# A change to a kernel

A Trainium2 kernel in Tile for eight cores. Each change is traced through the code before it is run; then its result is given, and at the end why.

## The inputs

From the reference program:

~~~python
kernel_name = 'mk_seq_postln_d1_jaxref_r4_73cf97'
~~~

The reference program's inputs, by name, type and shape, before any split over the cores:

~~~text
L0_attn_hidden_states: bfloat16 [2, 1024, 512]
L0_attn_Wq: bfloat16 [512, 2048]
L0_attn_Wk: bfloat16 [512, 2048]
L0_attn_Wv: bfloat16 [512, 2048]
L0_attn_Wo: bfloat16 [2048, 512]
L0_ffn_w_router: bfloat16 [512]
L0_ffn_wq: bfloat16 [512, 2048]
L0_ffn_bq: bfloat16 [2048]
L0_ffn_wk: bfloat16 [512, 1024]
L0_ffn_bk: bfloat16 [1024]
L0_ffn_wv: bfloat16 [512, 1024]
L0_ffn_bv: bfloat16 [1024]
L0_ffn_wo: bfloat16 [2048, 512]
L0_ffn_w_gate: bfloat16 [512, 2048]
L0_ffn_w_up: bfloat16 [512, 2048]
L0_ffn_w_down: bfloat16 [2048, 512]
L0_ffn_ln1_w: bfloat16 [512]
L0_ffn_ln2_w: bfloat16 [512]
~~~

## The kernel

This version passes the check below. Parts that the changes do not touch are left out, as marked.

~~~python
# ... lines 1 to 4 stand in the diff
BF = mybir.dt.bfloat16
F16 = mybir.dt.float16
F32 = mybir.dt.float32
U32 = mybir.dt.uint32
ACT = mybir.ActivationFunctionType
ALU = mybir.AluOpType
AX = mybir.AxisListType
ALL = ("core_a", "core_b", "hbm")
def input_shard_spec():
    return {
        "L0_attn_Wq": (None, ALL),
# ... lines 16 to 24 left out
def _tables():
    pos = np.arange(1024, dtype=np.float32)
    inv = (1.0 / 10000.0 ** (np.arange(0, 128, 2, dtype=np.float32) / np.float32(128))).astype(np.float32)
    ang = (pos[:, None] * inv[None, :]).astype(np.float32)
# ... lines 29 to 36 left out
def kernel(tc, ins, outs):
    import ml_dtypes
    nc = tc.nc
    out = outs[0]
    x = ins["L0_attn_hidden_states"]
    G8 = [list(range(8))]
    SC = 128.0 ** -0.5
# ... lines 44 to 48 left out
    eyeb_d = nc.inline_tensor(eye.astype(ml_dtypes.bfloat16), name="eye_bf")
# ... lines 50 to 53 left out
    corner[64:, 0, :] = -1e30
    corner[:64, 1, :] = -1e30
# ... lines 56 to 59 left out
    selm_d = nc.inline_tensor(selm, name="selm")
    nc.scalar.preload_act_table_set("natural_log_exp_and_others")
    with tc.sbuf_pool(name="w", bufs=1) as wp, tc.psum_pool(name="ps", bufs=2) as pp:
        pid = nc.sync.partition_id()
        def load(shape, dt, name, src, eng=None):
            t = wp.tile(shape, dt, name=name)
            (eng or nc.sync).dma_start(out=t[:], in_=src)
            return t
        eyeb = load([128, 128], BF, "eyeb", eyeb_d[:, :], nc.scalar)
        xx = wp.tile([128, 8192], BF, name="xx", tag="big")
        x0 = xx[:, 0:4096].rearrange("p (t d) -> p t d", d=512)
        xT0 = xx[:, 4096:8192].rearrange("p (k t) -> p k t", t=1024)
        x0v = x[0, :, :].rearrange("(t p) d -> p t d", p=128)
        nc.sync.dma_start(out=x0[:, 0:2, :], in_=x0v[:, 0:2, :])
        wqkv = [wp.tile([128, 4, 256], BF, name=f"w{nm}_sb") for nm in "qkv"]
        def loadw(i, eng):
# ... lines 76 to 86 stand in the diff
        cst = load([128, 256], F16, "cst", cs_d[bass.ds(pid, 1), :, :].rearrange("a p d -> (a p) d"))
        tok = load([128, 2], F16, "tok", tok_d[bass.ds(pid, 1), :, :].rearrange("a p d -> (a p) d"))
        wo_sb = wp.tile([128, 16, 512], BF, name="wo_sb")
        thr = load([128, 8, 128], BF, "thr", thr_d[bass.ds(pid, 1), :, :, :].rearrange("a p r d -> (a p) r d"))
        eyef = load([128, 128], F32, "eyef", eyef_d[:, :])
        iota = load([128, 128], F32, "iota", iota_d[:, :])
        selt = load([128, 2, 128], F16, "selt", selm_d[:, :, :])
        wr = load([128, 512], BF, "wr", ins["L0_ffn_w_router"][:].partition_broadcast(128))
        ln_bf = wp.tile([128, 2, 4], BF, name="ln_bf")
        nc.sync.dma_start(out=ln_bf[:, 0, :], in_=ins["L0_ffn_ln1_w"].rearrange("(k p) -> p k", p=128))
        nc.sync.dma_start(out=ln_bf[:, 1, :], in_=ins["L0_ffn_ln2_w"].rearrange("(k p) -> p k", p=128))
        fin_w = wp.tile([128, 4, 512], BF, name="fin_w", tag="t4")
        nc.sync.dma_start(out=fin_w[:, :, 0:256], in_=ins["L0_ffn_wq"].rearrange("(k p) n -> p k n", p=128))
        nc.sync.dma_start(out=fin_w[:, :, 256:384], in_=ins["L0_ffn_wk"].rearrange("(k p) n -> p k n", p=128))
        nc.sync.dma_start(out=fin_w[:, :, 384:512], in_=ins["L0_ffn_wv"].rearrange("(k p) n -> p k n", p=128))
        bias_r = wp.tile([1, 384], BF, name="bias_r")
        nc.sync.dma_start(out=bias_r[:, 0:256], in_=ins["L0_ffn_bq"][:].unsqueeze(0))
        nc.sync.dma_start(out=bias_r[:, 256:384], in_=ins["L0_ffn_bk"][:].unsqueeze(0))
        bv_bf = wp.tile([128, 1], BF, name="bv_bf")
        nc.sync.dma_start(out=bv_bf[:], in_=ins["L0_ffn_bv"].rearrange("(h p) -> p h", p=128))
        fwo_sb = wp.tile([128, 16, 512], BF, name="fwo_sb")
        wg_sb = wp.tile([128, 4, 2048], BF, name="wg_sb")
        wd_sb = wp.tile([128, 16, 512], BF, name="wd_sb")
        def pieces(dst, nm, pat):
            src = ins[nm].rearrange(pat, p=128)
# ... lines 112 to 118 stand in the diff
                inst.ins.name,
                mybir.DependencyInfo(mybir.DependencyClass.Sync, mybir.DependencyReason.DATA),
                reason="bulk transfers leave the queues free for the exchanges",
            )
        def load_after(inst, n):
            for _ in range(n):
                dst, src = bulk.pop(0)
                wait_for(nc.sync.dma_start(out=dst, in_=src), inst)
        def behind(inst, prev):
            if prev is not None:
                tc.add_manual_dep(
                    inst.ins,
                    prev.ins.name,
                    mybir.DependencyInfo(mybir.DependencyClass.NoSync, mybir.DependencyReason.DATA),
                    reason="issue order",
# ... lines 134 to 149 left out
        bv_f = wp.tile([128, 1], F32, name="bv_f")
        nc.gpsimd.tensor_copy(bv_f[:], bv_bf[:])
        w7 = wp.tile([128, 4, 896], F16, name="w7")
        lnq = wp.tile([128, 4], F32, name="lnq")
        nc.gpsimd.tensor_scalar_mul(lnq[:], ln_f[:, 0, :], SC)
        for k in range(4):
            nc.gpsimd.tensor_scalar_mul(w7[:, k, 0:256], fin_w[:, k, 0:256], lnq[:, k : k + 1])
            nc.gpsimd.tensor_scalar_mul(w7[:, k, 256:384], fin_w[:, k, 256:384], ln_f[:, 0, k : k + 1])
            nc.gpsimd.tensor_scalar_mul(w7[:, k, 768:896], fin_w[:, k, 384:512], ln_f[:, 0, k : k + 1])
        for k in range(4):
            src = w7[:, k, 0:384].rearrange("p (i u f) -> p i u f", i=3, u=2)
            dst = w7[:, k, 384:768].rearrange("p (i u f) -> p i u f", i=3, u=2)
            nc.gpsimd.tensor_scalar_mul(dst[:, :, 0, :], src[:, :, 1, :], -1.0)
            nc.gpsimd.tensor_copy(dst[:, :, 1, :], src[:, :, 0, :])
        brow = wp.tile([128, 768], F16, name="brow")
        nc.gpsimd.memset(brow[:], 0.0)
        nc.gpsimd.tensor_scalar_mul(brow[0:1, 0:256], bias_r[:, 0:256], SC)
        nc.gpsimd.tensor_copy(brow[0:1, 256:384], bias_r[:, 256:384])
        bs = brow[0:1, 0:384].rearrange("p (i u f) -> p i u f", i=3, u=2)
        bd = brow[0:1, 384:768].rearrange("p (i u f) -> p i u f", i=3, u=2)
# ... lines 170 to 173 left out
        rh = [[wp.tile([128, 8, 128], F16, name=f"rh{b}{h}") for h in range(2)] for b in range(2)]
        sall = [wp.tile([128, 8, 1], F32, name=f"sall{b}") for b in range(2)]
        rx = [wp.tile([128, 8, 112], F16, name=f"rx{b}") for b in range(2)]
        hall = [wp.tile([128, 8, 112], F16, name=f"hall{b}") for b in range(2)]
        ra = wp.tile([128, 2, 8, 32], F16, name="ra")
        tall = [wp.tile([128, 8, 512], BF, name=f"tall{b}") for b in range(2)]
        fin_all = wp.tile([128, 2, 512], BF, name="fin_all")
        idx_all = wp.tile([128, 2], F32, name="idx_all")
        def ps(tag, shape, dt=F32):
            return pp.tile(shape, dt, name=f"ps_{tag}", tag=tag)
        shared = [xT1[:], fin_all[:], idx_all[:], ra[:]]
        for b in range(2):
# ... lines 186 to 191 stand in the diff
                sent = cc.last_trigger
                cc.wait_inc(s, n, acquire=[dst])
                return sent
            def allgather(dst, src, pat="R p f -> S p R f", **kw):
                return exchange(dst, src, repeat=pat, **kw)
            def alltoall(dst, src):
                return exchange(dst, src, rearrange="R p S f -> S p R f")
            def xpose(t):
                pt = ps("A" if t % 2 else "B", [128, 4, 128], BF)
                for k in range(4):
                    nc.tensor.transpose(pt[:, k, :], x0[:, t, k * 128 : (k + 1) * 128], eyeb[:])
                if t % 2:
                    nc.scalar.activation(xT0[:, :, t * 128 : (t + 1) * 128], pt[:], ACT.Copy)
                else:
                    nc.vector.tensor_copy(xT0[:, :, t * 128 : (t + 1) * 128], pt[:])
            QT = [[wp.tile([128, 1024], F16, name=f"QT{b}{h}", tag=f"QT{h}") for h in range(2)] for b in range(2)]
            KT = [[wp.tile([128, 1024], F16, name=f"KT{b}{h}", tag=f"KT{h}") for h in range(2)] for b in range(2)]
            V = [wp.tile([128, 8, 256], F16, name=f"V{b}") for b in range(2)]
# ... lines 210 to 213 left out
            def proj(dst, w_sb, b, h, scale, c, gate=None):
                pq = ps("A", [128, 512])
                for k in range(4):
                    m = nc.tensor.matmul(pq[:], w_sb[:, k, h * 128 : (h + 1) * 128], xcols(b, k, 4 * c, 4 * c + 4), start=(k == 0), stop=(k == 3))
                    if k == 0:
                        behind(m, gate)
                nc.scalar.activation(dst[:, c * 512 : (c + 1) * 512], pq[:], ACT.Copy, scale=scale)
            def projV(b, t2, gate=None):
                pv = ps("A", [128, 2, 256])
                for u in range(2):
                    for k in range(4):
                        t = 2 * t2 + u
                        m = nc.tensor.matmul(pv[:, u, :], xcols(b, k, t, t + 1), wqkv[2][:, k, :], start=(k == 0), stop=(k == 3))
                        if u == 0 and k == 0:
                            behind(m, gate)
# ... lines 229 to 247 stand in the diff
                    elif i == 0:
# ... lines 249 to 295 stand in the diff
            xsT = wp.tile([128, 4, 2, 16], F32, name="xsT")
            hown = wp.tile([128, 2, 112], F16, name="hown")
            qk1 = [wp.tile([128, 3, 128], F16, name=f"qk1{b}") for b in range(2)]
            qk2 = [wp.tile([128, 3, 128], F16, name=f"qk2{b}") for b in range(2)]
            ks0 = wp.tile([128, 128], F16, name="ks0")
            fv = [wp.tile([128, 128], F16, name=f"fv{b}") for b in range(2)]
            Y = [None, None]
            def wo_part(b, h, gate=None):
                if h == 0:
                    Y[b] = ps("A", [128, 512])
                    nc.tensor.matmul(Y[b][:], eyeb[:], xr[:, b, :], start=True, stop=False)
                for g in range(8):
                    m = nc.tensor.matmul(Y[b][:], rh[b][h][:, g, :], wo_sb[:, 2 * g + h, :], start=False, stop=(h == 1 and g == 7))
                    if g == 0:
                        behind(m, gate)
                return m
            def score(b):
                y = Y[b]
                st = wp.tile([128, 6], F32, name="st")
                mv = wp.tile([128, 2], F32, name="mv")
                yw = wp.tile([128, 1], F32, name="yw")
                junk = wp.tile([128, 512], BF, name="junk")
                nc.vector.bn_stats(st[:], y[:])
                nc.vector.bn_aggr(mv[:], st[:])
                rstd = wp.tile([128, 1], F32, name="rstd")
                nc.scalar.activation(rstd[:], mv[:, 1:2], ACT.Ln, bias=eps5[:])
                nc.scalar.activation(rstd[:], rstd[:], ACT.Exp, scale=-0.5)
                nc.vector.scalar_tensor_tensor(junk[:], y[:], 1.0, wr[:], ALU.mult, ALU.mult, accum_out=yw[:])
                t0 = wp.tile([128, 1], F32, name="t0")
                nc.vector.tensor_scalar(t0[:], mv[:, 0:1], wsum[:], yw[:], ALU.mult, ALU.subtract)
                nc.vector.scalar_tensor_tensor(sc[b][:], t0[:], -1.0, rstd[:], ALU.mult, ALU.mult)
                allgather(sall[b][:], sc[b][:])
                nmr = wp.tile([128, 1], F32, name="nmr")
                nc.vector.scalar_tensor_tensor(nmr[:], mv[:, 0:1], -1.0, rstd[:], ALU.mult, ALU.mult)
                nc.scalar.activation(z[b][:], y[:], ACT.Identity, bias=nmr[:], scale=rstd[:])
                nc.vector.tensor_copy(ext[:, b, 1:2], sc[b][:])
                nc.vector.tensor_sub(ext[:, b, 2:3], sc[b][:], ext[:, b, 1:2])
                nc.vector.tensor_scalar(cr[b][:], mv[:, 1:2], rstd[:], rstd[:], ALU.mult, ALU.mult)
                nc.scalar.activation(cr[b][:], cr[b][:], ACT.Ln, bias=eps5[:], scale=4.0)
                nc.scalar.activation(cr[b][:], cr[b][:], ACT.Exp, scale=-0.5)
            def spread_rows(b):
                to = wp.tile([128, 512], BF, name="to", tag=f"to{b}")
                nc.vector.tensor_scalar(to[:], z[b][:], cr[b][:], 2.0, ALU.mult, ALU.mult)
                return allgather(tall[b][:], to[:])
# ... lines 340 to 344 left out
            def own_row(b):
                dg = wp.tile([128, 128], F32, name="dg")
                nc.vector.tensor_scalar_mul(dg[:], eyef[:], sc[b][:])
                srow = ps("A", [128, 128])
                nc.tensor.matmul(srow[:], ones_f[:], dg[:], start=True, stop=True)
                nc.scalar.activation(srs[b][:], srow[:], ACT.Copy)
            def compare(b, r0, r1):
                if b not in t4s:
                    t4s[b] = wp.tile([128, 2048], F16, name="t4", tag="t4")
                gm = t4s[b][:, 0:1024].rearrange("p (r i) -> p r i", i=128)
                for r in range(r0, r1):
                    nc.vector.scalar_tensor_tensor(gm[:, r, :], srs[b][:], sall[b][:, r, :], thr[:, r, :], ALU.subtract, ALU.is_lt)
            sel = wp.tile([128, 128], F16, name="sel")
            def rank(b):
                gm = t4s[b][:, 0:1024].rearrange("p (r i) -> p r i", i=128)
                rk = ps("A", [128, 1])
                for r in range(8):
                    nc.tensor.matmul(rk[:], gm[:, r, :], ones_h[:], start=(r == 0), stop=(r == 7))
                rks = wp.tile([128, 1], F32, name="rks")
                nc.vector.tensor_copy(rks[:], rk[:])
                nc.vector.tensor_scalar(sel[:], iota[:], rks[:], None, ALU.is_equal)
            def gather(b):
                gx = t4s[b][:, 1024:1920].rearrange("p (s k c) -> p s k c", s=8, k=7)
                for k0, k1 in ((0, 3), (3, 7)):
                    g = ps("A", [128, 4, 128])
                    for k in range(k0, k1):
                        if k < 4:
                            lhs = z[b][:, k * 128 : (k + 1) * 128]
                        elif k < 6:
                            lhs = cst[:, (k - 4) * 128 : (k - 3) * 128]
                        else:
                            lhs = ext[:, b, :]
                        nc.tensor.matmul(g[:, k - k0, :], lhs, sel[:], start=True, stop=True)
                    gv = g[:, 0 : k1 - k0, :].rearrange("p k (s c) -> p s k c", c=16)
                    if k0 == 0:
                        nc.vector.tensor_copy(gx[:, :, k0:k1, :], gv)
                    else:
                        nc.scalar.activation(gx[:, :, k0:k1, :], gv, ACT.Copy)
                return alltoall(rx[b][:], gx.rearrange("p s k c -> p s (k c)"))
            def own_slots(b, gate=None):
                xs = ps("A", [128, 112])
                for r in range(8):
                    m = nc.tensor.matmul(xs[:], eyeh[:], rx[b][:, r, :], start=(r == 0), stop=(r == 7))
                    if r == 0:
                        behind(m, gate)
                nc.vector.tensor_copy(hown[:, b, :], xs[:])
                sent = allgather(hall[b][:], hown[:, b, :])
                nc.scalar.activation(xsT[:, :, b, :], xs[:, 0:64].rearrange("p (k c) -> p k c", c=16), ACT.Copy)
                return sent
            mk = [wp.tile([128, 128], BF, name=f"mk{b}") for b in range(2)]
            def slot_qkv(b):
# ... lines 396 to 423 stand in the diff
                    H[:, :, 64:96].rearrange("p r (j c) -> p j r c", c=16),
# ... lines 425 to 469 stand in the diff
                    tp = ps("T", [128, 256], F16)
                    for c in range(b + 1):
# ... lines 472 to 494 stand in the diff
            xT1o = wp.tile([128, 512], BF, name="xT1o", tag="to0")
# ... lines 496 to 584 stand in the diff
            for k in range(4):
                for hh in range(16):
                    m = nc.tensor.matmul(xo[:, k], fwo_sb[:, hh, k * 128 : (k + 1) * 128], ra[:, :, hh // 2, (hh % 2) * 16 : (hh % 2 + 1) * 16], start=(hh == 0), stop=(hh == 15))
            for b in range(2):
                store_rows(b, m)
            xof = xo[:].rearrange("p k b c -> p k (b c)")
            x1 = wp.tile([128, 4, 32], F32, name="x1")
            nc.vector.tensor_add(x1[:], xof, xsf)
            h2 = wp.tile([128, 4, 32], F16, name="h2")
            nc.vector.tensor_mul(h2[:], x1[:], ln_f[:, 1, :].unsqueeze(2).broadcast_to([128, 4, 32]))
            sq2 = wp.tile([128, 4, 32], F16, name="sq2")
            nc.scalar.activation(sq2[:], x1[:], ACT.Square)
            xm = wp.tile([128, 4, 32], F16, name="xm", tag="inv")
            ms2 = ps("T", [128, 32])
# ... lines 599 to 601 left out
            nc.scalar.activation(rr2[:], ms2[:], ACT.Ln, bias=eps6[:])
            nc.scalar.activation(rr2[:], rr2[:], ACT.Exp, scale=-0.5)
            nc.scalar.activation(xm[:], xof, ACT.Copy)
            rb = rr2[:].unsqueeze(1).broadcast_to([128, 8, 32])
            hm = wp.tile([128, 16, 32], F16, name="hm")
            for q in range(4):
                pgu = ps("A" if q % 2 else "S", [128, 8, 32])
                for c in range(8):
                    w = wg_sb if c < 4 else wu_sb
                    col = (4 * q + c % 4) * 128
                    for k in range(4):
                        nc.tensor.matmul(pgu[:, c, :], w[:, k, col : col + 128], h2[:, k, :], start=(k == 0), stop=(k == 3))
                gu = wp.tile([128, 8, 32], F32, name="gu", bufs=2)
                nc.vector.tensor_mul(gu[:], pgu[:], rb)
                en = wp.tile([128, 4, 32], F32, name="en", bufs=2)
                nc.scalar.activation(en[:], gu[:, 0:4, :], ACT.Exp, scale=-1.0)
                gp = wp.tile([128, 4, 32], F32, name="gp", bufs=2)
                nc.gpsimd.tensor_mul(gp[:], gu[:, 0:4, :], gu[:, 4:8, :])
                nc.scalar.activation(en[:], en[:], ACT.Identity, bias=ones_f[:, 0:1])
                nc.vector.reciprocal(en[:], en[:])
                nc.vector.tensor_mul(hm[:, 4 * q : 4 * q + 4, :], gp[:], en[:])
            dn = ps("B", [128, 4, 32])
            nc.tensor.matmul(dn[:], eyeh[:], xm[:], start=True, stop=False)
            for k in range(4):
                for c in range(16):
                    nc.tensor.matmul(dn[:, k, :], wd_sb[:, c, k * 128 : (k + 1) * 128], hm[:, c, :], start=False, stop=(k == 3 and c == 15))
# ... lines 628 to 630 left out
            fp = ps("T", [32, 512])
            for k in range(4):
                nc.tensor.matmul(fp[:, k * 128 : (k + 1) * 128], xg[:, k, :], eyeh[:], start=(k == 0), stop=False)
            for k in range(4):
                nc.tensor.matmul(fp[:, k * 128 : (k + 1) * 128], fT[:, k, :], eyeh[:], start=False, stop=(k == 3))
# ... lines 636 to 640 left out
            nc.scalar.activation(frs[:], fmv[:, 1:2], ACT.Ln, bias=eps5[0:32, :])
            nc.scalar.activation(frs[:], frs[:], ACT.Exp, scale=-0.5)
            fob = wp.tile([32, 512], BF, name="fob")
            fnm = wp.tile([32, 1], F32, name="fnm")
            nc.vector.scalar_tensor_tensor(fnm[:], fmv[:, 0:1], -1.0, frs[:], ALU.mult, ALU.mult)
            nc.scalar.activation(fob[:, 256:512], fp[:, 256:512], ACT.Identity, bias=fnm[:], scale=frs[:])
            nc.vector.tensor_scalar(fob[:, 0:256], fp[:, 0:256], fmv[:, 0:1], frs[:], ALU.subtract, ALU.mult)
            allgather(fin_all[:], fob[:], "R (b p) f -> S (R p) b f", sizes={"b": 2, "p": 16})
            of = out[:, :, :].rearrange("b t f -> (b t) f")
            puts = [
# ... lines 651 to 654 stand in the diff
~~~

## The check

Each version is built for the chip and then run in the instruction-level simulator with its race detector on. The run must end, and the outputs must be finite and agree with the reference within bounds. A version can fail by a data race, a semaphore race, a deadlock, NaN or inf, wrong values, a read of memory that it has not written, or a refusal by the build. The simulator fills memory that was never written with NaN and refuses most reads of bytes that still belong to an earlier tile. Tile gives a tile its slot at its first write; tiles of one tag take their slots in the order in which the code first writes them, while other ready work may be reordered; a deadlock over slots is found when the kernel is built.

## Change 1, to the kernel above

~~~diff
--- before.py
+++ after.py
@@ -1,4 +1,3 @@
-from contextlib import ExitStack
 import numpy as np
 import concourse.bass as bass
 from concourse import mybir
@@ -76,11 +75,11 @@
             nm = ("L0_attn_Wq", "L0_attn_Wk", "L0_attn_Wv")[i]
             eng.dma_start(out=wqkv[i][:], in_=ins[nm].rearrange("(k p) n -> p k n", p=128))
         loadw(0, nc.scalar)
-        loadw(1, nc.scalar)
         nc.sync.dma_start(out=x0[:, 2:4, :], in_=x0v[:, 2:4, :])
+        loadw(1, nc.sync)
         nc.sync.dma_start(out=x0[:, 4:6, :], in_=x0v[:, 4:6, :])
         nc.sync.dma_start(out=x0[:, 6:8, :], in_=x0v[:, 6:8, :])
-        loadw(2, nc.scalar)
+        loadw(2, nc.sync)
         cornerb = load([128, 2, 64], BF, "cornerb", corner_d[:, :, :])
         eyeh = load([128, 128], F16, "eyeh", eyeh_d[:, :])
         xr = load([128, 2, 512], BF, "xr", x[:, bass.ds(pid * 128, 128), :].rearrange("b p d -> p b d"))
@@ -112,7 +111,7 @@
             n = dst.shape[1] // 4
             return [(dst[:, n * i : n * (i + 1), :], src[:, n * i : n * (i + 1), :]) for i in range(4)]
         bulk = pieces(wo_sb, "L0_attn_Wo", "(h p) n -> p h n") + pieces(fwo_sb, "L0_ffn_wo", "(h p) n -> p h n")
-        bulk += pieces(wg_sb, "L0_ffn_w_gate", "(k p) n -> p k n")
+        bulk += pieces(wg_sb, "L0_ffn_w_gate", "(k p) n -> p k n") + pieces(wd_sb, "L0_ffn_w_down", "(h p) n -> p h n")
         def wait_for(d, inst):
             tc.add_manual_dep(
                 d.ins,
@@ -186,6 +185,8 @@
             shared += [rh[b][0][:], rh[b][1][:], sall[b][:], rx[b][:], hall[b][:], tall[b][:]]
         with tc.collective(replica_groups=G8, shared_outs=shared, sems=17) as cc:
             sems = list(cc.sems)
+            order = tc.manual_schedule(engines={mybir.EngineType.PE, mybir.EngineType.DVE, mybir.EngineType.Activation})
+            order.__enter__()
             def exchange(dst, src, **kw):
                 s = sems.pop()
                 n = cc.remote_dma_broadcast_einops(dst, src, remote_sem=s, **kw)
@@ -229,19 +230,19 @@
                 nc.scalar.activation(V[b][:, 2 * t2 : 2 * t2 + 2, :], pv[:], ACT.Copy)
             class Pair:
                 pass
-            def front(b, h, i0):
+            def scores(b, h, i0):
                 o = Pair()
-                o.b, o.h, o.i0, o.rng, o.p = b, h, i0, [], []
+                o.b, o.h, o.i0, o.rng, o.p, o.sm = b, h, i0, [], [], []
+                banks = []
                 for i in (i0, i0 + 1):
                     lo, hi = max(0, i - 1), min(7, i + 1)
                     n = hi - lo + 1
                     off = lo - (i - 1)
                     o.rng.append((i, lo, n, off))
                     s = ps("S", [128, 384])
+                    banks.append(s)
                     a, e = off * 128, (off + n) * 128
-                    m = nc.tensor.matmul(s[:, a:e], QT[b][h][:, i * 128 : (i + 1) * 128], KT[b][h][:, lo * 128 : (hi + 1) * 128], start=True, stop=False)
-                    if i == i0:
-                        o.first = m
+                    nc.tensor.matmul(s[:, a:e], QT[b][h][:, i * 128 : (i + 1) * 128], KT[b][h][:, lo * 128 : (hi + 1) * 128], start=True, stop=False)
                     if n == 3:
                         sv = s[:].rearrange("p (a f) -> p a f", f=64)[:, 0:6:5, :]
                         nc.tensor.matmul(sv, eyeb[:], cornerb[:], start=False, stop=True)
@@ -249,47 +250,51 @@
                         nc.tensor.matmul(s[:, 320:384], eyeb[:], cornerb[:, 1, :], start=False, stop=True)
                     else:
                         nc.tensor.matmul(s[:, 0:64], eyeb[:], cornerb[:, 0, :], start=False, stop=True)
+                for (i, lo, n, off), s in zip(o.rng, banks):
+                    a, e = off * 128, (off + n) * 128
                     nmx = wp.tile([128, 1], F32, name="nmx", bufs=4)
                     nc.vector.tensor_reduce(nmx[:], s[:, a:e], axis=AX.X, op=ALU.max, negate=True)
                     p = wp.tile([128, 384], F16, name="p", bufs=4)
                     sm = wp.tile([128, 1], F32, name="sm", bufs=4)
-                    o.act = nc.scalar.activation(p[:, a:e], s[:, a:e], ACT.Exp, bias=nmx[:], accum_out=sm[:])
+                    nc.scalar.activation(p[:, a:e], s[:, a:e], ACT.Exp, bias=nmx[:], accum_out=sm[:])
+                    o.p.append(p)
+                    o.sm.append(sm)
+                return o
+            def normalise(o):
+                for (i, lo, n, off), p, sm in zip(o.rng, o.p, o.sm):
+                    a, e = off * 128, (off + n) * 128
                     rs = wp.tile([128, 1], F32, name="rs", bufs=4)
                     nc.vector.reciprocal(rs[:], sm[:])
-                    o.dve = nc.vector.tensor_scalar_mul(p[:, a:e], p[:, a:e], rs[:])
-                    o.p.append(p)
-                return o
-            def back(o, av):
-                b, h, i0 = o.b, o.h, o.i0
-                tp = ps("T", [128, 2, 384], F16)
+                    nc.vector.tensor_scalar_mul(p[:, a:e], p[:, a:e], rs[:])
+            def transposes(o):
+                o.tp = ps("T", [128, 2, 384], F16)
                 for (i, lo, n, off), p in zip(o.rng, o.p):
                     for c in range(n):
                         c0 = (off + c) * 128
-                        nc.tensor.transpose(tp[:, i - i0, c0 : c0 + 128], p[:, c0 : c0 + 128], eyeh[:])
-                pT = wp.tile([128, 768], F16, name="pT", bufs=3)
+                        o.last = nc.tensor.transpose(o.tp[:, i - o.i0, c0 : c0 + 128], p[:, c0 : c0 + 128], eyeh[:])
+            def probs(o, eng):
+                o.pT = wp.tile([128, 768], F16, name="pT", bufs=3)
                 a = o.rng[0][3] * 128
                 e = 384 + (o.rng[1][3] + o.rng[1][2]) * 128
-                tpf = tp[:].rearrange("p u f -> p (u f)")
-                if (i0 // 2) % 2 == 0:
-                    nc.vector.tensor_copy(pT[:, a:e], tpf[:, a:e])
+                tpf = o.tp[:].rearrange("p u f -> p (u f)")
+                if eng == "both":
+                    nc.vector.tensor_copy(o.pT[:, a:384], tpf[:, a:384])
+                    nc.scalar.activation(o.pT[:, 384:e], tpf[:, 384:e], ACT.Copy)
+                elif eng == "dve":
+                    nc.vector.tensor_copy(o.pT[:, a:e], tpf[:, a:e])
                 else:
-                    nc.scalar.activation(pT[:, a:e], tpf[:, a:e], ACT.Copy)
+                    nc.scalar.activation(o.pT[:, a:e], tpf[:, a:e], ACT.Copy)
+            def values(o, av):
                 for i, lo, n, off in o.rng:
                     for c in range(n):
-                        c0 = (i - i0) * 384 + (off + c) * 128
-                        o.last = nc.tensor.matmul(av[:, (i % 4) * 128 : (i % 4 + 1) * 128], V[b][:, lo + c, h * 128 : (h + 1) * 128], pT[:, c0 : c0 + 128], start=(c == 0), stop=(c == n - 1))
-            def step(o, *fns):
-                with ExitStack() as es:
-                    for m in (o.last, o.dve, o.act):
-                        es.enter_context(tc.issue_after(m.ins))
-                    for fn in fns:
-                        fn()
+                        c0 = (i - o.i0) * 384 + (off + c) * 128
+                        nc.tensor.matmul(av[:, (i % 4) * 128 : (i % 4 + 1) * 128], V[o.b][:, lo + c, o.h * 128 : (o.h + 1) * 128], o.pT[:, c0 : c0 + 128], start=(c == 0), stop=(c == n - 1))
             def Q(b, h, c):
-                return lambda o: proj(QT[b][h], wqkv[0], b, h, SC, c, o and o.first)
+                return lambda: proj(QT[b][h], wqkv[0], b, h, SC, c)
             def K(b, h, c):
-                return lambda o: proj(KT[b][h], wqkv[1], b, h, 1.0, c, o and o.first)
+                return lambda: proj(KT[b][h], wqkv[1], b, h, 1.0, c)
             def Vp(b, t2):
-                return lambda o: projV(b, t2, o and o.first)
+                return lambda: projV(b, t2)
             z = [wp.tile([128, 512], F16, name=f"z{b}") for b in range(2)]
             cr = [wp.tile([128, 1], F32, name=f"cr{b}") for b in range(2)]
             sc = [wp.tile([128, 1], F32, name=f"sc{b}") for b in range(2)]
@@ -396,28 +401,45 @@
                 H = hall[b]
                 sq = wp.tile([128, 4, 128], F16, name="sq")
                 Hk = H[:, :, 0:64].rearrange("p r (k c) -> p k r c", c=16)
-                first = nc.vector.tensor_mul(sq[:].rearrange("p k (r c) -> p k r c", c=16), Hk, Hk)
-                hT = wp.tile([128, 4, 128], F16, name="hT")
-                eT = wp.tile([128, 128], F16, name="eT")
-                nc.vector.tensor_copy(eT[:].rearrange("p (r c) -> p r c", c=16), H[:, :, 96:112])
-                nc.vector.tensor_copy(hT[:].rearrange("p k (r c) -> p k r c", c=16), Hk)
+                nc.vector.tensor_mul(sq[:].rearrange("p k (r c) -> p k r c", c=16), Hk, Hk)
+                pq = [ps("A", [128, 3, 128]) for _ in range(2)]
+                def half(u):
+                    for i in range(3):
+                        col = (3 * u + i) * 128
+                        for k in range(4):
+                            nc.tensor.matmul(pq[u][:, i, :], w7[:, k, col : col + 128], H[:, :, k * 16 : (k + 1) * 16], start=(i == 0 and k == 0), stop=False)
+                half(0)
                 ms = ps("B", [128, 129])
                 for k in range(4):
                     nc.tensor.matmul(ms[:, 0:128], mean_h[:], sq[:, k, :], start=(k == 0), stop=(k == 3))
                 for k in range(4):
                     nc.tensor.matmul(ms[:, 128:129], sq[:, k, :], mean_h[:, 0:1], start=(k == 0), stop=(k == 3))
-                pq = [ps("A", [128, 3, 128]) for _ in range(2)]
-                for u in range(2):
-                    for i in range(3):
-                        col = (3 * u + i) * 128
-                        for k in range(4):
-                            nc.tensor.matmul(pq[u][:, i, :], w7[:, k, col : col + 128], H[:, :, k * 16 : (k + 1) * 16], start=(i == 0 and k == 0), stop=False)
                 lnm = wp.tile([128, 129], F32, name="lnm")
                 nc.scalar.activation(lnm[:], ms[:], ACT.Ln, bias=eps6[:])
                 inv = wp.tile([128, 128], F16, name="inv")
                 nc.scalar.activation(inv[:], lnm[:, 0:128], ACT.Exp, scale=0.5)
                 rr = wp.tile([128, 129], F32, name="rr")
                 nc.scalar.activation(rr[:], lnm[:], ACT.Exp, scale=-0.5)
+                half(1)
+                hT = wp.tile([128, 4, 128], F16, name="hT")
+                eT = wp.tile([128, 128], F16, name="eT")
+                nc.vector.tensor_copy(eT[:].rearrange("p (r c) -> p r c", c=16), H[:, :, 96:112])
+                nc.vector.tensor_copy(hT[:].rearrange("p k (r c) -> p k r c", c=16), Hk)
+                for u in range(2):
+                    for i in range(3):
+                        col = (3 * u + i) * 128
+                        nc.tensor.matmul(pq[u][:, i, :], brow[:, col : col + 128], inv[:], start=False, stop=(i == 2))
+                ok = ps("T", [128, 129])
+                nc.tensor.matmul(ok[:, 0:128], selt[:, 0, :], eT[:], start=True, stop=True)
+                nc.tensor.matmul(ok[:, 128:129], eT[:], eyeh[:, 0:1], start=True, stop=True)
+                pv = ps("B", [128, 128])
+                for k in range(4):
+                    nc.tensor.matmul(pv[:], hT[:, k, :], w7[:, k, 768:896], start=(k == 0), stop=(k == 3))
+                nc.scalar.activation(fv[b][:], pv[:], ACT.Copy, scale=rr[:, 128:129])
+                return pq, rr, ok
+            def slot_rope(b, st):
+                pq, rr, ok = st
+                H = hall[b]
                 csr = wp.tile([128, 2, 128], F32, name="csr")
                 nc.vector.tensor_tensor(
                     csr[:].rearrange("p j (r c) -> p j r c", c=16),
@@ -425,45 +447,41 @@
                     rr[:, 0:128].rearrange("p (r c) -> p r c", c=16).unsqueeze(1).broadcast_to([128, 2, 8, 16]),
                     ALU.mult,
                 )
-                for u in range(2):
-                    for i in range(3):
-                        col = (3 * u + i) * 128
-                        nc.tensor.matmul(pq[u][:, i, :], brow[:, col : col + 128], inv[:], start=False, stop=(i == 2))
+                okc = wp.tile([128, 1], F32, name="okc")
+                nc.vector.tensor_copy(okc[:], ok[:, 128:129])
                 nc.vector.tensor_mul(qk1[b][:], pq[0][:], csr[:, 0:1, :].broadcast_to([128, 3, 128]))
                 nc.vector.tensor_mul(qk2[b][:], pq[1][:], csr[:, 1:2, :].broadcast_to([128, 3, 128]))
+                nc.vector.tensor_scalar(mk[b][:], ok[:, 0:128], okc[:], -1e30, ALU.is_gt, ALU.mult)
                 if b == 0:
                     nc.vector.tensor_add(ks0[:], qk1[0][:, 2, :], qk2[0][:, 2, :])
-                pv = ps("B", [128, 128])
-                for k in range(4):
-                    nc.tensor.matmul(pv[:], hT[:, k, :], w7[:, k, 768:896], start=(k == 0), stop=(k == 3))
-                nc.scalar.activation(fv[b][:], pv[:], ACT.Copy, scale=rr[:, 128:129])
-                ok = ps("T", [128, 129])
-                nc.tensor.matmul(ok[:, 0:128], selt[:, 0, :], eT[:], start=True, stop=True)
-                nc.tensor.matmul(ok[:, 128:129], eT[:], eyeh[:, 0:1], start=True, stop=True)
-                okc = wp.tile([128, 1], F32, name="okc")
-                nc.vector.tensor_copy(okc[:], ok[:, 128:129])
-                nc.vector.tensor_scalar(mk[b][:], ok[:, 0:128], okc[:], -1e30, ALU.is_gt, ALU.mult)
-                return first
-            def slot_softmax(b):
+            def slot_scores(b):
                 nk = 128 * (b + 1)
-                ga = wp.tile([128, 8, 2, 16], F16, name="ga")
-                av = ps("B", [128, 2, 128])
+                res = []
                 for h in range(2):
                     s = ps("S", [128, 256])
                     qs = (qk1[b][:, h, :], qk2[b][:, h, :])
+                    o = b * 128
+                    for u in range(2):
+                        for w, kk in enumerate((qk1[b], qk2[b])):
+                            nc.tensor.matmul(s[:, o : o + 128], qs[u], kk[:, 2, :], start=(u == 0 and w == 0), stop=False)
+                    nc.tensor.matmul(s[:, o : o + 128], eyeb[:], mk[b][:], start=False, stop=True)
                     if b == 1:
                         for u in range(2):
                             nc.tensor.matmul(s[:, 0:128], qs[u], ks0[:], start=(u == 0), stop=(u == 1))
-                    o = b * 128
-                    nc.tensor.matmul(s[:, o : o + 128], eyeb[:], mk[b][:], start=True, stop=False)
-                    for u in range(2):
-                        for w, kk in enumerate((qk1[b], qk2[b])):
-                            nc.tensor.matmul(s[:, o : o + 128], qs[u], kk[:, 2, :], start=False, stop=(u == 1 and w == 1))
                     nmx = wp.tile([128, 1], F32, name="fnmx", bufs=4)
                     nc.vector.tensor_reduce(nmx[:], s[:, 0:nk], axis=AX.X, op=ALU.max, negate=True)
                     p = wp.tile([128, 256], F16, name="fp", bufs=4)
                     sm = wp.tile([128, 1], F32, name="fsm", bufs=4)
                     nc.scalar.activation(p[:, 0:nk], s[:, 0:nk], ACT.Exp, bias=nmx[:], accum_out=sm[:])
+                    res.append((p, sm))
+                return res
+            def slot_softmax(b, res):
+                nk = 128 * (b + 1)
+                ga = wp.tile([128, 8, 2, 16], F16, name="ga")
+                av = ps("B", [128, 2, 128])
+                pTs = []
+                for h in range(2):
+                    p, sm = res[h]
                     rs = wp.tile([128, 1], F32, name="frs", bufs=4)
                     nc.vector.reciprocal(rs[:], sm[:])
                     nc.vector.tensor_scalar_mul(p[:, 0:nk], p[:, 0:nk], rs[:])
@@ -472,23 +490,30 @@
                         nc.tensor.transpose(tp[:, c * 128 : (c + 1) * 128], p[:, c * 128 : (c + 1) * 128], eyeh[:])
                     pT = wp.tile([128, 256], F16, name="fpT", bufs=4)
                     if h == 0:
+                        nc.scalar.activation(pT[:, 0:nk], tp[:, 0:nk], ACT.Copy)
+                    else:
                         nc.vector.tensor_copy(pT[:, 0:nk], tp[:, 0:nk])
-                    else:
-                        nc.scalar.activation(pT[:, 0:nk], tp[:, 0:nk], ACT.Copy)
+                    pTs.append(pT)
+                for h in range(2):
                     for c in range(b + 1):
-                        nc.tensor.matmul(av[:, h, :], fv[c][:], pT[:, c * 128 : (c + 1) * 128], start=(c == 0), stop=(c == b))
+                        nc.tensor.matmul(av[:, h, :], fv[c][:], pTs[h][:, c * 128 : (c + 1) * 128], start=(c == 0), stop=(c == b))
                     avv = av[:, h, :].rearrange("p (s c) -> p s c", c=16)
                     if h == 0:
+                        nc.scalar.activation(ga[:, :, h, :], avv, ACT.Identity, bias=bv_f[:])
+                    else:
                         nc.vector.tensor_scalar_add(ga[:, :, h, :], avv, bv_f[:])
-                    else:
-                        nc.scalar.activation(ga[:, :, h, :], avv, ACT.Identity, bias=bv_f[:])
                 return alltoall(ra[:, b], ga[:].rearrange("p s h c -> p s (h c)"))
+            slots = [(b, h, i0) for b in range(2) for h in range(2) for i0 in (0, 2, 4, 6)]
             for t in range(4):
                 xpose(t)
-            for fn in (Q(0, 0, 0), K(0, 0, 0), Vp(0, 0), Vp(0, 1)):
-                fn(None)
+            Q(0, 0, 0)()
+            K(0, 0, 0)()
             for t in range(4, 8):
                 xpose(t)
+            o = {0: scores(*slots[0])}
+            Q(0, 0, 1)()
+            K(0, 0, 1)()
+            normalise(o[0])
             pt = ps("T", [128, 4, 128], BF)
             for k in range(4):
                 nc.tensor.transpose(pt[:, k, :], xr[:, 1, k * 128 : (k + 1) * 128], eyeb[:])
@@ -496,89 +521,115 @@
             ev = nc.vector.tensor_copy(xT1o[:], pt[:].rearrange("p k t -> p (k t)"))
             allgather(xT1[:].rearrange("p r k t -> p r (k t)"), xT1o[:])
             load_after(ev, 2)
-            slots = [(b, h, i0) for b in range(2) for h in range(2) for i0 in (0, 2, 4, 6)]
             fill = [
-                [Q(0, 0, 1), K(0, 0, 1), Vp(0, 2)],
-                [Vp(0, 3), Q(0, 1, 0)],
-                [K(0, 1, 0)],
-                [K(0, 1, 1)],
-                [Q(0, 1, 1)],
+                [Vp(0, 0), Vp(0, 1)],
+                [Vp(0, 2), Q(0, 1, 0)],
+                [Vp(0, 3), K(0, 1, 0)],
+                [K(0, 1, 1), Q(0, 1, 1)],
                 [Q(1, 0, 0)],
-                [K(1, 0, 0), Vp(1, 0)],
-                [Vp(1, 1), K(1, 0, 1)],
-                [Q(1, 0, 1), Vp(1, 2), lambda o: step(o, lambda: wo_part(0, 0))],
-                [Vp(1, 3), lambda o: step(o, lambda: wo_part(0, 1), lambda: score(0))],
-                [Q(1, 1, 0), K(1, 1, 0), lambda o: step(o, lambda: own_row(0))],
-                [K(1, 1, 1), lambda o: step(o, lambda: compare(0, 0, 2))],
-                [Q(1, 1, 1), lambda o: step(o, lambda: compare(0, 2, 5))],
-                [lambda o: step(o, lambda: compare(0, 5, 8), lambda: rank(0))],
+                [K(1, 0, 0)],
+                [K(1, 0, 1), Vp(1, 0)],
+                [Vp(1, 1), Q(1, 0, 1)],
+                [Q(1, 1, 0), K(1, 1, 0)],
+                [Vp(1, 2), Vp(1, 3)],
+                [lambda: wo_part(0, 0), lambda: wo_part(0, 1)],
+                [K(1, 1, 1)],
+                [Q(1, 1, 1)],
+                [],
                 [],
                 [],
             ]
-            nload = [2, 2, 1, 1, 1, 1, 0, 0, 2, 2, 2, 0, 0, 0, 0, 0]
-            nxt = front(*slots[0])
-            for n, (b, h, i0) in enumerate(slots):
-                cur = nxt
+            chain = {
+                11: lambda: score(0),
+                12: lambda: own_row(0),
+                13: lambda: compare(0, 0, 3),
+                14: lambda: compare(0, 3, 8),
+                15: lambda: rank(0),
+            }
+            nload = [2, 2, 2, 1, 1, 2, 2, 1, 0, 2, 2, 1, 0, 0, 0, 0]
+            state = {}
+            def finish_values(m):
+                b, h, i0 = slots[m]
                 if i0 == 0:
-                    aT = wp.tile([128, 8, 128], F16, name="aT", bufs=2)
+                    state["aT"] = wp.tile([128, 8, 128], F16, name="aT", bufs=2)
                 if i0 % 4 == 0:
-                    av = ps("B", [128, 512])
-                if n == 0:
-                    for fn in fill[0]:
-                        fn(cur)
+                    state["av"] = ps("B", [128, 512])
+                values(o[m], state["av"])
+            def evac_values(m):
+                b, h, i0 = slots[m]
+                if i0 % 4 == 2:
+                    q4 = (i0 // 4) * 4
+                    avv = state["av"][:].rearrange("p (a f) -> p a f", f=128)
+                    if m == 15:
+                        nc.vector.tensor_copy(state["aT"][:, q4 : q4 + 2, :], avv[:, 0:2, :])
+                        nc.scalar.activation(state["aT"][:, q4 + 2 : q4 + 4, :], avv[:, 2:4, :], ACT.Copy)
+                    else:
+                        nc.vector.tensor_copy(state["aT"][:, q4 : q4 + 4, :], avv)
+                if i0 == 6:
+                    alltoall(rh[b][h][:], state["aT"][:])
+            for n in range(16):
                 if n < 15:
-                    nxt = front(*slots[n + 1])
-                back(cur, av)
+                    o[n + 1] = scores(*slots[n + 1])
                 if n > 0:
-                    for fn in fill[n]:
-                        fn(cur)
+                    finish_values(n - 1)
+                fs = fill[n]
+                if fs:
+                    fs[0]()
+                transposes(o[n])
+                if n > 0:
+                    evac_values(n - 1)
+                probs(o[n], "both" if n == 15 else "dve" if n % 2 else "act")
+                if n < 15:
+                    normalise(o[n + 1])
                 if n == 4:
                     wu_t = wp.tile([128, 8192], BF, name="wu_t", tag="big")
                     wu_sb = wu_t[:].rearrange("p (k n) -> p k n", k=4)
                     bulk.extend(pieces(wu_sb, "L0_ffn_w_up", "(k p) n -> p k n"))
                     nc.vector.reduce_sum(wsum[:], wr[:], axis=AX.X)
-                load_after(cur.last, nload[n])
-                if i0 % 4 == 2:
-                    q4 = (i0 // 4) * 4
-                    nc.vector.tensor_copy(aT[:, q4 : q4 + 4, :], av[:].rearrange("p (a f) -> p a f", f=128))
-                if i0 == 6:
-                    alltoall(rh[b][h][:], aT[:])
+                for fn in fs[1:]:
+                    fn()
+                if n == 15:
+                    finish_values(15)
+                    evac_values(15)
+                if n in chain:
+                    chain[n]()
+                load_after(o[n].last, nload[n])
             assert not bulk
-            bulk = pieces(wd_sb, "L0_ffn_w_down", "(h p) n -> p h n")
             wo_part(1, 0)
             gather(0)
-            wo_last = wo_part(1, 1)
+            wo_part(1, 1)
+            own_slots(0)
             score(1)
-            m = own_slots(0)
-            load_after(m, 1)
             own_row(1)
-            slot_qkv(0)
+            qkv0 = slot_qkv(0)
             compare(1, 0, 8)
             rank(1)
-            m = gather(1)
-            load_after(m, 1)
-            slot_softmax(0)
-            m = own_slots(1)
-            load_after(m, 2)
+            gather(1)
+            slot_rope(0, qkv0)
+            soft0 = slot_scores(0)
+            own_slots(1)
+            slot_softmax(0, soft0)
             ix = ps("T", [16, 2])
             for b in range(2):
                 nc.tensor.matmul(ix[:, b : b + 1], hown[:, b, 96:112], eyeh[:, 0:1], start=True, stop=True)
             ixs = wp.tile([16, 2], F32, name="ixs")
             nc.vector.tensor_copy(ixs[:], ix[:])
-            slot_qkv(1)
-            m = spread_rows(0)
-            m = spread_rows(1)
-            ra_sent = slot_softmax(1)
+            allgather(idx_all[:], ixs[:], "R p f -> S (R p) f")
+            spread_rows(0)
+            spread_rows(1)
             gs = ps("T", [128, 2, 16])
             nc.tensor.matmul(gs[:], selt[:, 1, :], hown[:, :, 96:112], start=True, stop=True)
             gt = wp.tile([128, 32], F32, name="gt")
             nc.scalar.activation(gt[:], gs[:].rearrange("p b c -> p (b c)"), ACT.Exp, scale=-1.0)
+            qkv1 = slot_qkv(1)
+            slot_rope(1, qkv1)
+            soft1 = slot_scores(1)
+            slot_softmax(1, soft1)
             nc.vector.tensor_scalar_add(gt[:], gt[:], 1.0)
             nc.vector.reciprocal(gt[:], gt[:])
             xg = wp.tile([128, 4, 32], F16, name="xg")
             xsf = xsT[:].rearrange("p k b c -> p k (b c)")
             nc.vector.tensor_add(xg[:], xsf, xsf)
-            allgather(idx_all[:], ixs[:], "R p f -> S (R p) f")
             idx_u = wp.tile([128, 2], U32, name="idx_u")
             nc.vector.tensor_copy(idx_u[:], idx_all[:])
             xo = ps("B", [128, 4, 2, 16])
@@ -651,4 +702,5 @@
                 nc.gpsimd.indirect_dma_start(out=of, out_offset=bass.IndirectOffsetOnAxis(ap=idx_u[:, b : b + 1], axis=0), in_=fin_all[:, b, :], in_offset=None)
                 for b in range(2)
             ]
+            order.__exit__(None, None, None)
             tc.declare_no_dep(puts[1].ins, puts[0].ins, reason="the row numbers of the two batches are disjoint")
~~~

### Trace

1. Hunks in order.
- The `ExitStack` import is dropped.
- `loadw(1)` and `loadw(2)` move from the scalar queue to sync.
- The `wd_sb` pieces join `bulk` early.
- `order = tc.manual_schedule(engines={PE, DVE, Activation})` is entered inside the collective and left after `puts`.
- `front`/`back`/`step` become `scores`, `normalise`, `transposes`, `probs`, `values` (tags S, T, p, sm, rs, pT).
- `slot_qkv` is split into `slot_qkv` and `slot_rope`. Its two `ps("A", [128, 3, 128])` tiles, `rr` and `ok` are now returned and read later.
- `slot_softmax` is split into `slot_scores` and `slot_softmax`; copies swap between ACT and DVE.
- The main loop is rewritten (`fill`, `chain`, `nload`, B tiles in `state`).
- The tail is reordered, and the idx exchange moves up.

2. Loads. `wqkv[1]` and `wqkv[2]` are still written by one DMA each before any reader. The queue differs, but no bytes do. The removed `ExitStack` was used only by `step`, which is gone too. Closed.

3. Does `bulk` run dry exactly at `assert not bulk`? It starts as 4 (wo) + 4 (fwo) + 4 (wg) + 4 (wd) = 16. `load_after(ev, 2)` leaves 14. Trips 0 to 3 take 2+2+2+1 = 7, leaving 7. At n=4, four wu pieces make 11, and `nload[4:]` is 1+2+2+1+0+2+2+1 = 11. It ends at zero.

4. Semaphores: `sems=17`. Exchanges: xT1 1, rh 4, score 2, gather 2, own_slots 2, idx 1, spread_rows 2, slot_softmax 2, fin_all 1. The sum is 17, so each pop has its own semaphore.

5. Are Q, K and V written before use in the new loop?
- First trip: slot 0 needs QT tiles 0–1 and KT tiles 0–2, from `Q(0,0,0)` and `K(0,0,0)`. Slot 1 needs KT tile 4, from `K(0,0,1)`, before the loop. Values of slot 0 run at n=1 and read V tiles 0–2, written at n=0.
- Middle: slot 8 is scored at n=7 after `Q(1,0,0)` (n=4) and `K(1,0,0)` (n=5). Slot 9 is scored at n=8 and needs `K(1,0,1)` (n=6). Values of slot 9 at n=10 need V[1] tile 4, from `Vp(1, 2)` at n=9.
- Last: slot 13 at n=12 needs `K(1,1,1)` from n=11; slot 14 at n=13 needs `Q(1,1,1)` from n=12.
All are written earlier in trace order.

6. Can a shared QT or KT slot be taken too early? `QT{h}` has one slot. QT[1][0] is written at n=4, and the last reader of QT[0][0] is `scores` of slot 3, at n=2. QT[1][1] is written at n=8, and slot 7 was scored at n=6. The "big" slot passes to `wu_t` at n=4, after xT0's last readers `K(0,1,1)` and `Q(0,1,1)` at n=3. These order themselves.

7. Loop slots under fixed order.
- S: two banks per `scores`, both read by that same call, before the next `scores`.
- p (`bufs=4`): `scores(n+1)` needs slot n-1's tiles back; `transposes(n-1)` came a trip earlier.
- T: written by `transposes(n)` and read by `probs(n)` in the same trip.
- B: opened at i0 of 0 or 4 and evacuated at 2 or 6.
- A: Y[0] is held from n=10 to `score(0)` at n=11; `K(1, 1, 1)` between them takes the other bank and frees it on ACT at once.
The loop gets through.

8. `slot_scores` for b=1: the group on columns 128–255 closes before `s[:, 0:128]` opens with `start=(u == 0)`. The Trainium skill's PSUM page says a first matmul clears bits over the bank, not data. The finished half therefore keeps its values, and nothing accumulates onto it later.

9. Tail up to `slot_qkv(0)`, tag A with two banks (`tc.psum_pool(name="ps", bufs=2)`; `ps` passes no other count). `wo_part(1, 0)` holds Y[1] in one bank. `gather(0)` cycles its two `g` tiles through the other, each evacuated inside `gather`. `own_slots(0)` uses that same other bank for `xs`. `score(1)` frees Y[1]; its readers on DVE and ACT lie inside `score`. `own_row(1)` takes a bank for `srow` and frees it through the ACT copy. Both banks can then be had.

10. `slot_qkv(0)`: `pq = [ps("A", [128, 3, 128]) for _ in range(2)]`. `half(0)` first writes pq[0] and `half(1)` first writes pq[1], so both A banks are occupied. The `brow` matmuls add to both. Who reads them? Formerly the two `tensor_mul` lines stood in `slot_qkv` itself. Now they stand in `slot_rope`: `nc.vector.tensor_mul(qk1[b][:], pq[0][:], ...)` and `nc.vector.tensor_mul(qk2[b][:], pq[1][:], ...)`. No line of the new `slot_qkv` reads pq.

11. What asks for tag A before `slot_rope(0, qkv0)`? The tail reads `qkv0 = slot_qkv(0)`, `compare(1, 0, 8)`, `rank(1)`, `gather(1)`, `slot_rope(0, qkv0)`. `rank(1)` does `rk = ps("A", [128, 1])`, first written by its matmul. That third tile of tag A needs the bank of pq[0], which is released after the qk1 `tensor_mul` on DVE. `gather(1)` would ask for two more.

12. Can DVE run that `tensor_mul` first? In trace order DVE has, after `compare(1, 0, 8)`: `nc.vector.tensor_copy(rks[:], rk[:])`, the `is_equal` into `sel`, the copy of `g` in `gather(1)`, then the `csr` product and the qk1 multiply. The `rks` copy waits for PE's `rk` matmuls. Those wait for the bank of pq[0], which waits for the qk1 multiply, behind the `rks` copy on the same engine. With DVE under `manual_schedule` the order stays as written, so the cycle is rk matmul → pq[0] release → qk1 multiply → rks copy → rk matmul. Without the fixed order, the multiply could be lifted ahead, since it needs only pq, `cst` and `rr`. The new block names DVE and PE precisely. Finding: a closed wait cycle over tag A.

13. Does the same occur for b=1? `qkv1 = slot_qkv(1)` is followed directly by `slot_rope(1, qkv1)`, so pq is read before another A tile is asked for. `ok` in T is held across `gather(1)`, which uses no T. `ms` and `pv` in B are read by ACT inside `slot_qkv`. Only the first batch is caught.

14. Weighing. Counts, semaphores, producers and loop slots agree. The one fault is in steps 10 to 12: two banks of tag A are held by pq while `rank(1)` needs a third, with the releasing reads later in the fixed DVE order. It does not depend on timing and should be met when slots are assigned in the build, before values exist. The remaining doubt is whether `manual_schedule` truly holds trace order, since the Trainium skill does not say. The forecast is a deadlock over PSUM slots.

Verdict before the run: it deadlocks (chance of passing: 5 in 100).

### Result

The version deadlocked.

~~~text
concourse.bass_interp.DeadlockException: Deadlock detected!
Tile ps_A_1321 (needed by I-1322, InstMatmult from kernel.py::367) is waiting for a slot of tag 'A' of pool 'ps' (bufs=2); all of that tag's slots are held by ps_A_1252, ps_A_1253.
If the tiles on a line above must be live at the same time, raise bufs= for their tag or give some of them another tag.
Core 0, ins I-1323, InstMatmult from kernel.py::367 deadlocked waiting for instruction I-1322, InstMatmult from kernel.py::367 to start in instruction I-1323
Core 0, ins I-1324, InstMatmult from kernel.py::367 deadlocked waiting for instruction I-1323, InstMatmult from kernel.py::367 to start in instruction I-1324
Core 0, ins I-1331, InstTensorCopy from kernel.py::369 deadlocked waiting for instruction I-1329, InstMatmult from kernel.py::367 to complete in instruction I-1331
Core 0, ins I-1332, InstTensorScalarPtr from kernel.py::370 deadlocked waiting for instruction I-1331, InstTensorCopy from kernel.py::369 to complete in instruction I-1332
Core 0, ins I-1334, InstMatmult from kernel.py::382 deadlocked waiting for instruction I-1332, InstTensorSca
~~~

## Trying a fix

Steps 10 to 12 found it: `ps_A_1321` is `rk` of `rank(1)`, held off by pq as `ps_A_1252` and `ps_A_1253`; line 369 is the `rks` copy. The message is cut. Both pq reads must precede `rank(1)`; moving `slot_rope(0, qkv0)` keeps `compare(1, 0, 8)` in between.

~~~diff
--- before.py
+++ after.py
@@ -604,7 +604,7 @@
             qkv0 = slot_qkv(0)
             compare(1, 0, 8)
+            slot_rope(0, qkv0)
             rank(1)
             gather(1)
-            slot_rope(0, qkv0)
             soft0 = slot_scores(0)
             own_slots(1)
~~~

The two pq multiplies now precede the `rks` copy on DVE and depend on nothing in `rank(1)` or `gather(1)`, so both A banks come free and the cycle is open. `ok` in T is freed earlier too, and no tile or semaphore is added. The second batch already has this order. What remains is a fault that the deadlock hid in the reordered tail, perhaps a race or a value error resting on left-out lines. Chance of passing: 85 in 100.

The patched version passed the check.

The pass confirms that reading `pq` before `rank(1)` cures the deadlock for the check; no chip ran it. "Both pq reads must precede `rank(1)`" is too strong: the qk1 multiply would free the one bank that `rk` and then the two `g` tiles could take in turn. The patch gives up placing `slot_rope(0, qkv0)` behind the send of `gather(1)`. The second batch needs no mending.

## Why change 1 failed

The deciding rule, that a tile's first write waits while its tag's `bufs` slots are held, comes from the message. In the kernel before the change both multiplies stood inside `slot_qkv(0)`, ahead of `rank(1)`, and waited for nothing in `rank(1)`, so the banks could come free for `rk`.

On a chip. The build stops while the instructions are being ordered, so no program exists and nothing reaches a chip.

The trace in hindsight. Steps 10 to 12 decided it. Recounted: 16 bulk pieces, 2 and 7 taken, 4 added, 11 left and 11 loaded; 17 exchanges for `sems=17`; both agree. Two details are false, and neither alters the finding. Step 12 says that the multiply needs `cst`; it reads `pq` and `csr`, and `csr` is made from `H`, which is `hall[0]`, and `rr`. Step 6 has the "big" slot pass to `wu_t` at n=4, where the tile is only made; by the order of `bulk` its first piece is loaded at n=9, still after the last readers of `xT0`. The guess in step 14, that `manual_schedule` holds the written order, is borne out for DVE by the deadlock itself: the multiply that would free a bank waits for nothing in the cycle except its place behind the `rks` copy, and it was not taken ahead. The pass of the patched version settles steps 3, 4 and 8 for the check, since it shares those lines.

To carry over. When a helper is split so that the last reads of its tiles move to a later call, and the engines' order is fixed as written, list every tile of the same tag first written between the two calls. The tiles still held and those live beside them at one time must fit in `bufs`; tiles that are released in turn can share one slot.
